# A change to a kernel

A Trainium2 kernel in Tile for eight cores. Each change is traced through the code before it is run; then its result is given, and at the end why.

## The reference

~~~python
import numpy as np
import jax
import jax.numpy as jnp
def _softmax(x, axis=-1):
    return jax.nn.softmax(x, axis=axis)
def _gelu(x):
    return jax.nn.gelu(x, approximate=True)
def _silu(x):
    return jax.nn.silu(x)
def _sigmoid(x):
    return jax.nn.sigmoid(x)
def _layernorm(x, axis=-1, eps=1e-5):
    m = jnp.mean(x, axis=axis, keepdims=True)
    v = jnp.var(x, axis=axis, keepdims=True)
    return (x - m) / jnp.sqrt(v + eps)
def _scatter_add(tgt, idx, src, axis=0):
    return tgt.at[idx].add(src)
def _segment_sum(src, seg, n):
    return jax.ops.segment_sum(src, seg, n)
kernel_name = 'mk_conv_preact_d1_conv_nhwc192_6e5b9d'
def setup_float32(seed: int = 0):
    np.random.seed(seed)
    _w = jnp.asarray
    def _rec_inputs():
        import jax
        import jax.numpy as jnp
        _gk = jax.random.key(0)
        x = -4.65e-05 + 0.9999 * jax.random.normal(jax.random.fold_in(_gk, 1), (4, 256, 256, 192), jnp.float32)
        return x
    x = _rec_inputs()
    def _L0_conv_setup():
        import jax, jax.numpy as jnp
        import numpy as np
        WS = 8
        DR = 2
        HD = 32
        NHEAD = 6
        C = 192
        SHIFT = WS // 2
        DP = WS // DR
        NQ = WS * WS
        NK = DP * DP
        def _rel_index():
            coords = np.array([[i, j] for i in range(WS) for j in range(WS)])
            idx = coords[:, None, :] - coords[None, :, :] + WS - 1
            idx = idx[:, :WS * WS // DR // DR, :]
            return idx
        def _shift_mask(nh, nw):
            p, r, s = (WS, DR, WS - SHIFT)
            m = np.zeros((nh, nw, p, p, p // r, p // r), dtype=bool)
            m[-1, :, :s, :, s // r:, :] = True
            m[-1, :, s:, :, :s // r, :] = True
            m[:, -1, :, :s, :, s // r:] = True
            m[:, -1, :, s:, :, :s // r] = True
            return m.reshape(1, 1, nh * nw, p * p, (p // r) ** 2)
        key = jax.random.key(0)
        ks = jax.random.split(key, 10)
        d = {}
        d['x'] = jax.random.normal(ks[0], (4, 256, 256, C), dtype=jnp.float32)
        sc = C ** (-0.5)
        d['Wq'] = jax.random.normal(ks[1], (C, C), dtype=jnp.float32) * sc
        d['bq'] = jax.random.normal(ks[2], (C,), dtype=jnp.float32) * 0.01
        d['Wk'] = jax.random.normal(ks[3], (C, C), dtype=jnp.float32) * sc
        d['bk'] = jax.random.normal(ks[4], (C,), dtype=jnp.float32) * 0.01
        d['Wv'] = jax.random.normal(ks[5], (C, C), dtype=jnp.float32) * sc
        d['bv'] = jax.random.normal(ks[6], (C,), dtype=jnp.float32) * 0.01
        d['Wo'] = jax.random.normal(ks[7], (C, C), dtype=jnp.float32) * sc
        d['bo'] = jax.random.normal(ks[8], (C,), dtype=jnp.float32) * 0.01
        d['rel_table'] = jax.random.normal(ks[9], (NHEAD, 2 * WS - 1, 2 * WS - 1), dtype=jnp.float32) * 0.02
        return d
    _L0_conv_all = _L0_conv_setup()
    _L0_conv_in = {k: v for k, v in _L0_conv_all.items() if k in ('Wq', 'bq', 'Wk', 'bk', 'Wv', 'bv', 'Wo', 'bo', 'rel_table', )}
    del _L0_conv_all
    return {
        "x": x,
        "L0_conv_Wq": _L0_conv_in["Wq"],
        "L0_conv_bq": _L0_conv_in["bq"],
        "L0_conv_Wk": _L0_conv_in["Wk"],
        "L0_conv_bk": _L0_conv_in["bk"],
        "L0_conv_Wv": _L0_conv_in["Wv"],
        "L0_conv_bv": _L0_conv_in["bv"],
        "L0_conv_Wo": _L0_conv_in["Wo"],
        "L0_conv_bo": _L0_conv_in["bo"],
        "L0_conv_rel_table": _L0_conv_in["rel_table"],
    }
def reference_float32(x, L0_conv_Wq, L0_conv_bq, L0_conv_Wk, L0_conv_bk, L0_conv_Wv, L0_conv_bv, L0_conv_Wo, L0_conv_bo, L0_conv_rel_table):
    import jax
    import jax.numpy as jnp
    def _L0_conv_ref(x, Wq, bq, Wk, bk, Wv, bv, Wo, bo, rel_table):
        import jax, jax.numpy as jnp
        import numpy as np
        WS = 8
        DR = 2
        HD = 32
        NHEAD = 6
        C = 192
        SHIFT = WS // 2
        DP = WS // DR
        NQ = WS * WS
        NK = DP * DP
        def _rel_index():
            coords = np.array([[i, j] for i in range(WS) for j in range(WS)])
            idx = coords[:, None, :] - coords[None, :, :] + WS - 1
            idx = idx[:, :WS * WS // DR // DR, :]
            return idx
        def _shift_mask(nh, nw):
            p, r, s = (WS, DR, WS - SHIFT)
            m = np.zeros((nh, nw, p, p, p // r, p // r), dtype=bool)
            m[-1, :, :s, :, s // r:, :] = True
            m[-1, :, s:, :, :s // r, :] = True
            m[:, -1, :, :s, :, s // r:] = True
            m[:, -1, :, s:, :, :s // r] = True
            return m.reshape(1, 1, nh * nw, p * p, (p // r) ** 2)
        b, H, W, c = x.shape
        nh, nw = (H // WS, W // WS)
        x = jnp.roll(x, (-SHIFT, -SHIFT), axis=(1, 2))
        xw = x.reshape(b, nh, WS, nw, WS, c).transpose(0, 1, 3, 2, 4, 5)
        xd = xw.reshape(b, nh, nw, DP, DR, DP, DR, c).max(axis=(4, 6))
        xq = xw.reshape(b, nh * nw, NQ, c)
        xd = xd.reshape(b, nh * nw, NK, c)
        q = (xq @ Wq + bq).reshape(b, nh * nw, NQ, NHEAD, HD).transpose(3, 0, 1, 2, 4)
        k = (xd @ Wk + bk).reshape(b, nh * nw, NK, NHEAD, HD).transpose(3, 0, 1, 2, 4)
        v = (xd @ Wv + bv).reshape(b, nh * nw, NK, NHEAD, HD).transpose(3, 0, 1, 2, 4)
        scale = HD ** (-0.5)
        attn = jnp.einsum('hbwpc,hbwqc->hbwpq', q * scale, k)
        idx = _rel_index()
        bias = rel_table[:, idx[:, :, 0], idx[:, :, 1]]
        attn = attn + bias[:, None, None]
        mask = jnp.asarray(_shift_mask(nh, nw))
        attn = jnp.where(mask, -jnp.inf, attn)
        probs = jax.nn.softmax(attn, axis=-1)
        out = jnp.einsum('hbwpq,hbwqc->hbwpc', probs, v)
        out = out.transpose(1, 2, 3, 0, 4).reshape(b, nh * nw, NQ, NHEAD * HD)
        out = out @ Wo + bo
        out = out.reshape(b, nh, nw, WS, WS, c).transpose(0, 1, 3, 2, 4, 5).reshape(b, H, W, c)
        out = jnp.roll(out, (SHIFT, SHIFT), axis=(1, 2))
        return out
    def _gn(v, G=32, eps=1e-5):
        B_, H_, W_, C_ = v.shape
        g = v.reshape(B_, H_, W_, G, C_ // G)
        m = jnp.mean(g, axis=(1, 2, 4), keepdims=True)
        s = jnp.var(g, axis=(1, 2, 4), keepdims=True)
        return ((g - m) / jnp.sqrt(s + eps)).reshape(v.shape)
    def _ln_c(v, eps=1e-6):
        m = jnp.mean(v, axis=-1, keepdims=True)
        s = jnp.var(v, axis=-1, keepdims=True)
        return (v - m) / jnp.sqrt(s + eps)
    def _ln_t(v, eps=1e-5):
        m = jnp.mean(v, axis=-1, keepdims=True)
        s = jnp.var(v, axis=-1, keepdims=True)
        return (v - m) / jnp.sqrt(s + eps)
    def _to_tokens(v):
        B_, H_, W_, C_ = v.shape
        return v.reshape(B_, H_ * W_, C_)
    def _from_tokens(t, like):
        return t.reshape(like.shape)
    x = x + _L0_conv_ref(_gn(x), L0_conv_Wq, L0_conv_bq, L0_conv_Wk, L0_conv_bk, L0_conv_Wv, L0_conv_bv, L0_conv_Wo, L0_conv_bo, L0_conv_rel_table)
    return x
_drawn_inputs = setup_float32
def setup_float32(seed=0):
    import zlib
    import numpy as np
    out = dict(_drawn_inputs(seed))
    spreads = {}
    factors = {'L0_conv_bq': 54.664,
     'L0_conv_bk': 64.0,
     'L0_conv_bv': 7.232,
     'L0_conv_bo': 7.412,
     'L0_conv_rel_table': 8.0}
    for name, (base, spread) in spreads.items():
        noise = np.random.default_rng([zlib.crc32(name.encode()), seed]).standard_normal(out[name].shape)
        drawn = base * np.exp(spread * noise) if base else spread * noise
        out[name] = jnp.asarray(drawn.astype(out[name].dtype))
    for name, factor in factors.items():
        out[name] = (out[name] * factor).astype(out[name].dtype)
    return out
def setup_inputs():
    return {k: jnp.asarray(v).astype(jnp.bfloat16) for k, v in setup_float32(0).items()}
def reference(**inputs):
    out = reference_float32(**{k: v.astype(jnp.float32) for k, v in inputs.items()})
    return jax.tree.map(lambda v: v.astype(jnp.bfloat16), out)
~~~

## The kernel

This version passes the check below.

~~~python
import ml_dtypes
import numpy as np
from concourse import bass, mybir
from concourse.kernels.custom_comms.operand import get_peer_info
from concourse.libnrt import PhysicalAddress, logical_to_physical_core_id
BF = mybir.dt.bfloat16
F32 = mybir.dt.float32
ET = mybir.EngineType
ACTF = mybir.ActivationFunctionType
ALU = mybir.AluOpType
AX = mybir.AxisListType
NB = 4
LA = 13
XB = 17
GORD = (0, 1, 2, 3, 7, 4, 5, 6)
NG = 32
SCALE = 32.0 ** -0.5
def input_shard_spec():
    return {}
def rank_pa(arm, r):
    return PhysicalAddress.from_phys(logical_to_physical_core_id(arm.logical - arm.logical % 8 + r))
def row_parts(gr):
    if gr < 7:
        return [(32 * gr + 4, 0, 32)]
    return [(228, 0, 28), (0, 28, 4)]
def host_consts():
    bf = ml_dtypes.bfloat16
    c = {}
    p = np.arange(128)
    g = np.arange(32)
    vm = np.zeros((128, 96), np.float32)
    for h in range(3):
        vm[(p % 64) // 16 == h, h * 32:(h + 1) * 32] = 1
    km = np.concatenate([p[:, None] // 32 == np.arange(4)[None], p[:, None] % 64 // 32 == np.arange(2)[None]], 1).astype(np.float32)
    ga = np.zeros((128, 256), np.float32)
    ga[:32, 0:128] = p[None] // 6 == g[:, None]
    ga[:32, 128:256] = (128 + p[None] % 64) // 6 == g[:, None]
    c["f"] = np.concatenate([vm, km, p[:, None] % 32 == 0, ga], 1).astype(np.float32)
    col = np.arange(64)
    sel = np.zeros((128, 8, 64), np.float32)
    for w in range(8):
        sel[((col % 16) // 4) * 32 + w * 4 + col % 4, w, col] = 1
    t = np.arange(64)
    j, i = t // 8, t % 8
    kn = np.arange(16)
    j2, i2 = kn // 4, kn % 4
    mrow = ((i[:, None] < 4) != (i2[None] < 2)) * -1e30
    mcol = ((j[:, None] < 4) != (j2[None] < 2)) * -1e30
    mr = np.tile(mrow, (2, 6))
    mc = np.tile(mcol, (2, 6))
    mr[:64] = 0
    c["b"] = np.concatenate([np.eye(128), np.ones((128, 32)), mr, sel.reshape(128, 512)], 1).astype(bf)
    tab = np.zeros((8, 128, 96), np.float32)
    tab[7] = mc
    c["mcol"] = tab.astype(bf)
    return c
def kernel(tc, ins, outs):
    nc = tc.nc
    out = outs[0]
    x = ins["x"]
    W = {n: ins["L0_conv_W" + n] for n in "qkvo"}
    B = {n: ins["L0_conv_b" + n] for n in "qkvo"}
    rel = ins["L0_conv_rel_table"]
    hc = {k: nc.inline_tensor(v, name="c_" + k) for k, v in host_consts().items()}
    pid = nc.partition_id()
    is0 = pid == 0
    with (
        tc.sbuf_pool(name="const", bufs=1) as cp,
        tc.sbuf_pool(name="x", bufs=XB) as xp,
        tc.sbuf_pool(name="work", bufs=2) as wp,
        tc.psum_pool(name="gram", bufs=1) as gp,
        tc.psum_pool(name="ps", bufs=7) as sp,
    ):
        cb = cp.tile([128, 768], BF, name="cb")
        cf = cp.tile([128, 359], F32, name="cf")
        mcol = cp.tile([128, 96], BF, name="mcol")
        ident, ones, mrow, selw = cb[:, 0:128], cb[:, 128:160], cb[:, 160:256], cb[:, 256:768]
        vmask, kmask, sel4 = cf[:, 0:96], cf[:, 96:102], cf[:, 102:103]
        gTA, gTB = cf[0:32, 103:231], cf[0:32, 231:359]
        qTA = cp.tile([128, 16, 64], BF, name="qTA")
        qTB = cp.tile([128, 8, 64], BF, name="qTB")
        Kbd = cp.tile([128, 6, 256], BF, name="Kbd")
        Vbd = [cp.tile([128, 16, 96], BF, name=f"Vbd{i}") for i in range(2)]
        P = [cp.tile([128, 8, 2, 64], BF, name="P")] * 2
        aT = [cp.tile([97, 2, 1024], BF, name="aT")] * 2
        osb = [cp.tile([128, 1536], BF, name=f"osb{i}") for i in range(2)]
        land = [cp.tile([128, 7, 1536], BF, name=f"land{i}") for i in range(NB)]
        smine = [cp.tile([32, 2], F32, name=f"smine{i}") for i in range(4)]
        sall = [cp.tile([32, 8, 2], F32, name=f"sall{i}") for i in range(4)]
        xdB = [cp.tile([128, 2, 2, 64], BF, name=f"xdB{i}") for i in range(2)]
        half = cp.tile([32, 1], F32, name="half")
        xg = {}
        def load(G, eng, eng2=None, eng3=None):
            eng2, eng3 = eng2 or eng, eng3 or eng
            b, g = divmod(G, 8)
            t = xp.tile([128, 8, 192], BF, name="xg", tag="xg")
            xg[G] = t
            tf = t[:].rearrange("p j c -> p (j c)")
            c0 = pid * 32
            c1 = ((pid + 1) % 8) * 32
            parts = row_parts(GORD[g])
            if len(parts) == 1:
                r0 = parts[0][0]
                xr = x[b].rearrange("h w c -> (h w) c")[bass.ds(c0 + (r0 * 256 + 4), 32 * 256)].rearrange("(h w j) c -> h w j c", h=32, j=8)
                eng.dma_start(out=tf[:, 0:768], in_=xr[:, 0:4, 0:4, :].rearrange("h w j c -> w h (j c)"))
                eng2.dma_start(out=tf[0:96, 768:1536], in_=xr[:, 0:3, 4:8, :].rearrange("h w j c -> w h (j c)"))
                eng3.dma_start(out=tf[96:128, 768:1536], in_=x[b, r0:r0 + 32, bass.ds(c1, 4), :].rearrange("h j c -> h (j c)"))
                return
            for r0, lo, n in parts:
                xr = x[b, r0:r0 + n]
                for w in range(3):
                    (eng, eng2)[w % 2].dma_start(out=tf[w * 32 + lo:w * 32 + lo + n], in_=xr[:, bass.ds(c0 + 4 + 8 * w, 8), :].rearrange("h j c -> h (j c)"))
                eng3.dma_start(out=tf[96 + lo:96 + lo + n, 0:768], in_=xr[:, bass.ds(c0 + 28, 4), :].rearrange("h j c -> h (j c)"))
                eng3.dma_start(out=tf[96 + lo:96 + lo + n, 768:1536], in_=xr[:, bass.ds(c1, 4), :].rearrange("h j c -> h (j c)"))
        wA = cp.tile([128, 640], BF, name="wA")
        wB = cp.tile([128, 640], BF, name="wB")
        woA = cp.tile([97, 192], BF, name="woA")
        woB = cp.tile([96, 192], BF, name="woB")
        braw = cp.tile([128, 6], BF, name="braw")
        brev = cp.tile([64, 6, 16], BF, name="brev")
        with tc.manual_schedule():
            nc.scalar.dma_start(out=cb[:], in_=hc["b"][:, :])
            for G in range(8):
                load(G, nc.sync, nc.sync, nc.gpsimd)
            nc.gpsimd.memset(half[:], -0.5)
            nc.gpsimd.memset(P[0][:, :, :, 48:64], 0.0)
            nc.gpsimd.memset(aT[0][96:97, 0], 1.0)
            for i in range(2):
                nc.gpsimd.memset(xdB[i][:], 0.0)
            nc.gpsimd.dma_start(out=cf[:], in_=hc["f"][:, :])
            for o, n in ((0, "q"), (192, "k"), (448, "v")):
                nc.gpsimd.dma_start(out=wA[:, o:o + 192], in_=W[n][0:128, :])
                for u in range(2):
                    nc.gpsimd.dma_start(out=wB[u * 64:u * 64 + 64, o:o + 192], in_=W[n][128:192, :])
            nc.vector.memset(braw[:], 0.0)
            for k, n in enumerate("qk"):
                nc.gpsimd.dma_start(out=braw[:, 2 * k:2 * k + 1], in_=B[n][0:128].rearrange("(p o) -> p o", o=1), allow_slow_non_contiguous=True)
                for u in range(2):
                    nc.gpsimd.dma_start(out=braw[u * 64:u * 64 + 64, 2 * k + 1:2 * k + 2], in_=B[n][128:192].rearrange("(p o) -> p o", o=1),
                                        allow_slow_non_contiguous=True)
            nc.gpsimd.dma_start(out=braw[0:96, 4:6], in_=B["v"].rearrange("(c p) -> p c", p=96), allow_slow_non_contiguous=True)
            for h in range(6):
                for kk in range(2):
                    nc.sync.dma_start(
                        out=brev[:, h, kk * 8:(kk + 1) * 8],
                        in_=bass.AP(rel[:].tensor, rel[:].offset + h * 225 + (kk + 6) * 15, [[1, 8], [15, 8], [1, 8]]),
                        allow_slow_non_contiguous=True)
            load(8, nc.sync)
            load(9, nc.sync)
            for G in range(10, XB):
                load(G, nc.sync)
            nc.gpsimd.dma_start(out=mcol[:], in_=hc["mcol"][bass.ds(pid, 1)].rearrange("o p f -> (o p) f"))
            nc.gpsimd.dma_start(out=woA[96:97, :], in_=B["o"].rearrange("(o d) -> o d", o=1))
            nc.gpsimd.dma_start(out=woA[0:96, :], in_=W["o"][0:96, :])
            nc.gpsimd.dma_start(out=woB[:], in_=W["o"][96:192, :])
        ball = cp.tile([128, 6], F32, name="ball")
        bias2 = cp.tile([128, 2, 2, 4, 96], BF, name="bias2")
        def late_consts():
            for w in (wA, wB):
                nc.vector.tensor_copy(out=w[:, 384:448], in_=w[:, 320:384])
            nc.vector.tensor_scalar(out=ball[:, 0:2], in0=braw[:, 0:2], scalar1=SCALE, scalar2=None, op0=ALU.mult)
            nc.vector.tensor_copy(out=ball[:, 2:6], in_=braw[:, 2:6])
        def bias_tiles():
            bias = wp.tile([64, 6, 16], BF, name="bias", tag="bias", bufs=1)
            for kn in range(16):
                j2, i2 = divmod(kn, 4)
                kr = 15 - (i2 * 4 + j2)
                nc.scalar.activation(out=bias[:, :, kn:kn + 1], in_=brev[:, :, kr:kr + 1], func=ACTF.Copy)
            return bias
        def bias_done(bias):
            bps = sp.tile([128, 512], F32, name="bps", tag="ps")
            for w2 in range(2):
                nc.tensor.matmul(out=bps[64 * w2:64 * w2 + 64, 0:96], lhsT=ident[0:64, 0:64],
                                 rhs=bias[:].rearrange("p h k -> p (h k)"), start=True, stop=True)
            nc.scalar.activation(out=bias2[:, 0].rearrange("p s a f -> p (s a) f"), in_=bps[:, 0:96].unsqueeze(1).to_broadcast([128, 8, 96]), func=ACTF.Copy)
            nc.gpsimd.tensor_tensor(out=bias2[:, 0, 1, 2:4, :], in0=bias2[:, 0, 1, 2:4, :], in1=mcol[:].unsqueeze(1).to_broadcast([128, 2, 96]), op=ALU.add)
        def wrap_bias():
            nc.gpsimd.tensor_copy(out=bias2[:, 1], in_=bias2[:, 0])
            rb = bias2[:, 1].rearrange("p s (a o) f -> p (s a) o f", o=2)[:, :, 1, :]
            nc.gpsimd.tensor_tensor(out=rb, in0=rb, in1=mrow.unsqueeze(1).to_broadcast([128, 4, 96]), op=ALU.add)
        gram, Wf, bvec, xT, xd = {}, {}, {}, {}, {}
        def bank(name):
            return sp.tile([128, 512], F32, name=name, tag="ps")
        def bankh(name):
            return sp.tile([128, 1024], BF, name=name, tag="ps")
        sqs, fold = {}, {}
        def squares(G, eng=None):
            sqs[G] = wp.tile([128, 1536], BF, name="sq", tag="sq")
            xf = xg[G][:].rearrange("p j c -> p (j c)")
            if eng == "act":
                nc.scalar.activation(out=sqs[G][:], in_=xf, func=ACTF.Square)
                return
            (eng or nc.gpsimd).tensor_tensor(out=sqs[G][:], in0=xf, in1=xf, op=ALU.mult)
        def sums(G):
            b, g = divmod(G, 8)
            if g == 0:
                gram[b] = gp.tile([128, 512], F32, name="gram", tag="gram")
            gm = gram[b]
            sq = sqs[G]
            xf = xg[G][:].rearrange("p j c -> p (j c)")
            for v, (t, c0) in enumerate(((xf, 0), (sq[:], 192))):
                for j in range(8):
                    q = j % 4
                    nc.tensor.matmul(out=gm[q * 32:q * 32 + 32, c0:c0 + 192], lhsT=ones, rhs=t[:, j * 192:(j + 1) * 192],
                                     start=(g == 0 and v == 0 and j < 4), stop=(g == 7 and v == 1 and j >= 4), skip_group_check=True)
        def stats_red(b):
            gm = gram[b]
            red = fold[b] = wp.tile([128, 2, 32], F32, name="red", tag="red")
            nc.vector.tensor_reduce(out=red[:].rearrange("p s g -> p (s g)"), in_=gm[:, 0:384].rearrange("p (g f) -> p g f", f=6),
                                    axis=AX.X, op=ALU.add)
        def stats_send(cc, b):
            red = fold[b]
            ps = bank("ps")
            for v in range(2):
                nc.tensor.matmul(out=ps[0:32, v:v + 1], lhsT=red[:, v, :], rhs=sel4,
                                 start=(v == 0), stop=(v == 1), skip_group_check=True)
            nc.vector.tensor_copy(out=smine[b][:], in_=ps[0:32, 0:2])
            cc.remote_dma_broadcast_einops(sall[b][:], smine[b][:], remote_sem=cc.sems[2 * NB + 1 + b], repeat="R p f -> S p R f")
            cc.wait_inc(cc.sems[2 * NB + 1 + b], 16, acquire=[sall[b][:]])
        def fold1(b):
            n = 6.0 * 65536.0
            mv = wp.tile([32, 2], F32, name="mv", tag="mv")
            nc.vector.tensor_reduce(out=mv[:], in_=sall[b][:].rearrange("p r f -> p f r"), axis=AX.X, op=ALU.add)
            rm = wp.tile([32, 2], F32, name="rm", tag="rm")
            msq = wp.tile([32, 1], F32, name="msq", tag="msq")
            nc.vector.tensor_scalar(out=rm[:, 1:2], in0=mv[:, 0:1], scalar1=-1.0 / n, scalar2=None, op0=ALU.mult)
            nc.vector.tensor_tensor(out=msq[:], in0=rm[:, 1:2], in1=rm[:, 1:2], op=ALU.mult)
            nc.vector.scalar_tensor_tensor(out=msq[:], in0=mv[:, 1:2], scalar=1.0 / n, in1=msq[:], op0=ALU.mult, op1=ALU.subtract)
            nc.vector.tensor_scalar(out=msq[:], in0=msq[:], scalar1=0.0, scalar2=1e-5, op0=ALU.max, op1=ALU.add)
            nc.gpsimd.tensor_tensor(out=rm[:, 0:1], in0=msq[:], in1=half[:], op=ALU.pow)
            fold[b] = rm
        def fold2(b):
            rm = fold[b]
            ps = bank("ps2")
            nc.tensor.matmul(out=ps[:, 0:2], lhsT=gTA, rhs=rm[:], start=True, stop=False, skip_group_check=True)
            nc.tensor.matmul(out=ps[:, 2:4], lhsT=gTB, rhs=rm[:], start=False, stop=True, skip_group_check=True)
            ch = wp.tile([128, 2, 2], F32, name="ch", tag="ch")
            nc.vector.tensor_copy(out=ch[:].rearrange("p k s -> p (k s)"), in_=ps[:, 0:4])
            wf = wp.tile([128, 2, 640], BF, name="wf", tag="wf")
            for k, w in enumerate((wA, wB)):
                nc.vector.tensor_scalar(out=wf[:, k, 0:192], in0=w[:, 0:192], scalar1=ch[:, k, 0:1], scalar2=SCALE, op0=ALU.mult, op1=ALU.mult)
                nc.vector.tensor_scalar(out=wf[:, k, 192:640], in0=w[:, 192:640], scalar1=ch[:, k, 0:1],
                                        scalar2=None, op0=ALU.mult)
            hl = wp.tile([128, 2, 2], BF, name="hl", tag="hl")
            nc.vector.tensor_copy(out=hl[:, :, 0], in_=ch[:, :, 1])
            nc.vector.tensor_tensor(out=hl[:, :, 1], in0=ch[:, :, 1], in1=hl[:, :, 0], op=ALU.subtract)
            nc.vector.tensor_scalar(out=hl[:, 1, :], in0=hl[:, 1, :], scalar1=0.5, scalar2=None, op0=ALU.mult)
            fold[b] = wf, hl
        def fold3(b):
            wf, hl = fold[b]
            pb = bank("pb")
            jobs = [(0, 128, 0, 0)] + [(128, 192, 64 * u, 2) for u in range(2)] + [(192, 320, 0, 4)]
            jobs += [(320, 448, 0, 6), (448, 544, 0, 8), (544, 640, 0, 10)]
            for n, (c0, c1, lo, o) in enumerate(jobs):
                for k in range(2):
                    nc.tensor.matmul(out=pb[lo:lo + c1 - c0, o:o + 2], lhsT=wf[:, k, c0:c1], rhs=hl[:, k, :],
                                     start=(n == 0 and k == 0), stop=(n == len(jobs) - 1 and k == 1), skip_group_check=True)
            bb = wp.tile([128, 6], F32, name="bb", tag="bb")
            bv = wp.tile([128, 6], F32, name="bv", tag="bv")
            nc.vector.tensor_reduce(out=bb[:, 0:4], in_=pb[:, 0:8].rearrange("p (m u) -> p m u", u=2), axis=AX.X, op=ALU.add)
            nc.vector.tensor_reduce(out=bb[0:96, 4:6], in_=pb[0:96, 8:12].rearrange("p (m u) -> p m u", u=2), axis=AX.X, op=ALU.add)
            nc.vector.tensor_tensor(out=bv[:, 0:4], in0=bb[:, 0:4], in1=ball[:, 0:4], op=ALU.add)
            nc.vector.tensor_tensor(out=bv[0:96, 4:6], in0=bb[0:96, 4:6], in1=ball[0:96, 4:6], op=ALU.add)
            Wf[b], bvec[b] = wf, bv
        def nrow(G):
            return 8
        xTB = {}
        def pool2(dst, src, nj, ni, wst):
            if ni == 8:
                v = src.rearrange("p j (g f u) -> p j g f u", g=2, u=2)
                nc.vector.tensor_tensor(out=dst.rearrange("p g (j f) -> p j g f", j=nj), in0=v[:, :, :, :, 0], in1=v[:, :, :, :, 1], op=ALU.max)
            else:
                v = src.rearrange("p j (h g w i u) -> p j h g w i u", h=2, g=2, w=8, u=2)
                d = dst.rearrange("p g (j w h i) -> p g j w h i", j=nj, w=8, h=2)
                for h in range(2):
                    for g in range(2):
                        nc.vector.tensor_tensor(out=d[:, g, :, :, h, :], in0=v[:, :, h, g, :, :, 0], in1=v[:, :, h, g, :, :, 1], op=ALU.max)
        def t_A(G):
            xT[G] = wp.tile([128, 1024], BF, name="xT", tag="xT")
            xd[G] = wp.tile([128, 2, 128], BF, name="xd", tag="xd")
            tp = bankh("tp")
            for j in range(8):
                nc.tensor.transpose(out=tp[:, j * 128:(j + 1) * 128], in_=xg[G][:, j, 0:128], identity=ident)
            nc.scalar.activation(out=xT[G][:], in_=tp[:], func=ACTF.Copy)
        def pool_A(G):
            m1 = wp.tile([128, 4, 128], BF, name="m1", tag="m1", bufs=1)
            v = xT[G][:].rearrange("p (j u f) -> p j u f", u=2, f=128)
            nc.vector.tensor_tensor(out=m1[:], in0=v[:, :, 0, :], in1=v[:, :, 1, :], op=ALU.max)
            pool2(xd[G][:], m1[:], 4, nrow(G), None)
        def t_B(G):
            xTB[G] = wp.tile([128, 512], BF, name="xTB", tag="xTB")
            tp = bankh("tpb")
            for j in range(4):
                for q in range(2):
                    nc.tensor.transpose(out=tp[64 * q:64 * q + 64, j * 128:(j + 1) * 128], in_=xg[G][:, q * 4 + j, 128:192], identity=ident)
            nc.scalar.activation(out=xTB[G][:], in_=tp[:, 0:512], func=ACTF.Copy)
        def pool_B(G):
            m1 = wp.tile([128, 2, 128], BF, name="m1b", tag="m1b")
            v = xTB[G][:].rearrange("p (j u f) -> p j u f", u=2, f=128)
            nc.vector.tensor_tensor(out=m1[:], in0=v[:, :, 0, :], in1=v[:, :, 1, :], op=ALU.max)
            for q in range(2):
                pool2(xdB[G % 2][64 * q:64 * q + 64, :, q, :], m1[64 * q:64 * q + 64], 2, nrow(G), None)
        qb = {}
        def q_main(G):
            wf, bv = Wf[G // 8], bvec[G // 8]
            qb = [bank("qp") for _ in range(2)]
            for h in range(2):
                nc.tensor.matmul(out=qb[h][:], lhsT=wf[:, 0, 0:128], rhs=xT[G][:, h * 512:(h + 1) * 512], start=True, stop=False, skip_group_check=True)
            for h in range(2):
                nc.tensor.matmul(out=qb[h][:], lhsT=wf[64 * h:64 * h + 64, 1, 0:128], rhs=xTB[G][64 * h:64 * h + 64, :],
                                 start=False, stop=True, skip_group_check=True)
            for h in range(2):
                nc.scalar.activation(out=qTA[:].rearrange("p w (a i) -> p a w i", i=8)[:, h * 4:(h + 1) * 4],
                                     in_=qb[h][:].rearrange("p (a w i) -> p a w i", w=16, i=8), func=ACTF.Identity, bias=bv[:, 0:1])
        def q_rest(G):
            wf, bv = Wf[G // 8], bvec[G // 8]
            qb = [bank("qr") for _ in range(2)]
            xa = xT[G][:].rearrange("p (j w u i) -> p u j w i", w=8, u=2, i=8)
            xb = xTB[G][:].rearrange("p (j w u i) -> p u j w i", w=8, u=2, i=8)
            for q in range(2):
                for h in range(2):
                    nc.tensor.matmul(out=qb[q][64 * h:64 * h + 64, 0:256], lhsT=wf[:, 0, 128:192], rhs=xa[:, h, 4 * q:4 * q + 4],
                                     start=True, stop=False, skip_group_check=True)
            for h in range(2):
                for q in range(2):
                    nc.tensor.matmul(out=qb[q][64 * h:64 * h + 64, 0:256], lhsT=wf[64 * q:64 * q + 64, 1, 128:192],
                                     rhs=xb[64 * q:64 * q + 64, h], start=False, stop=True, skip_group_check=True)
            for q in range(2):
                nc.scalar.activation(out=qTB[:].rearrange("p w (a i) -> p a w i", i=8)[:, 4 * q:4 * q + 4],
                                     in_=qb[q][:, 0:256].rearrange("p (a w i) -> p a w i", w=8, i=8), func=ACTF.Identity, bias=bv[:, 1:2])
        def keys(G):
            b, u = G // 8, G % 2
            wf, bv = Wf[b], bvec[b]
            kp = bank("kp")
            src = (xd[G][:].rearrange("p g k -> p (g k)"), xdB[u][:].rearrange("p g q k -> p (g q k)"))
            for c in range(2):
                for k in range(2):
                    nc.tensor.matmul(out=kp[:, c * 256:(c + 1) * 256], lhsT=wf[:, k, 192 + c * 128:320 + c * 128], rhs=src[k],
                                     start=(c == 0 and k == 0), stop=(c == 1 and k == 1), skip_group_check=True)
            kT = wp.tile([128, 2, 256], BF, name="kT", tag="kT", bufs=1)
            for c in range(2):
                nc.scalar.activation(out=kT[:, c, :], in_=kp[:, c * 256:(c + 1) * 256], func=ACTF.Identity, bias=bv[:, 2 + c:3 + c])
            kTs[G] = kT
        kTs = {}
        def kmasked(G):
            kT = kTs[G]
            for c, h0, h1 in ((0, 0, 4), (1, 4, 6)):
                nc.gpsimd.tensor_tensor(out=Kbd[:, h0:h1], in0=kT[:, c].unsqueeze(1).to_broadcast([128, h1 - h0, 256]),
                                        in1=kmask[:, h0:h1].unsqueeze(2).to_broadcast([128, h1 - h0, 256]), op=ALU.mult)
        vt = {}
        def vtok(G):
            b, u = G // 8, G % 2
            wf = Wf[b]
            vp = bank("vt")
            for g in range(2):
                for k in range(2):
                    nc.tensor.matmul(out=vp[:, g * 192:(g + 1) * 192],
                                     lhsT=xd[G][:, g, :] if k == 0 else xdB[u][:, g].rearrange("p q k -> p (q k)"),
                                     rhs=wf[:, k, 448:640], start=(g == 0 and k == 0), stop=(g == 1 and k == 1), skip_group_check=True)
            vt[G] = wp.tile([128, 2, 192], BF, name="vt", tag="vt", bufs=1)
            nc.scalar.activation(out=vt[G][:].rearrange("p g d -> p (g d)"), in_=vp[:, 0:384], func=ACTF.Copy)
        def vals(G, w4):
            u = G % 2
            vp = bank("vp")
            for w in range(4):
                g, w8 = divmod(w4 * 4 + w, 8)
                for c in range(2):
                    nc.tensor.matmul(out=vp[64 * c:64 * c + 64, w * 96:(w + 1) * 96], lhsT=selw[:, w8 * 64:(w8 + 1) * 64],
                                     rhs=vt[G][:, g, c * 96:(c + 1) * 96], start=(w == 0), stop=(w == 3), skip_group_check=True)
            vps[w4] = vp
        vps = {}
        def vmasked(G, w4):
            u = G % 2
            vp = vps[w4]
            nc.vector.tensor_tensor(out=Vbd[u][:, w4 * 4:w4 * 4 + 4, :], in0=vp[:, 0:384].rearrange("p (w d) -> p w d", d=96),
                                    in1=vmask.unsqueeze(1).to_broadcast([128, 4, 96]), op=ALU.mult)
        Ss = {}
        def kw(lo, hi, h0, h1, w):
            g, w8 = divmod(w, 8)
            return Kbd[lo:hi, h0:h1].rearrange("p h (g j w i) -> p h g j w i", g=2, j=4, w=8)[:, :, g, :, w8, :]
        def scores(G, s):
            g = G % 8
            u = G % 2
            S = Ss[G, s] = bank("S")
            for w2 in range(2):
                lo, hi = 64 * w2, 64 * w2 + 64
                nc.tensor.matmul(out=S[lo:hi, 0:384], lhsT=ident[:, lo:hi], rhs=bias2[:, int(GORD[g] == 7), s],
                                 start=True, stop=False, skip_group_check=True)
            for a in range(4):
                for w2 in range(2):
                    w = (s * 4 + a) * 2 + w2
                    nc.tensor.matmul(out=S[64 * w2:64 * w2 + 64, a * 96:a * 96 + 64], lhsT=qTA[:, w, :], rhs=kw(0, 128, 0, 4, w),
                                     start=False, stop=False, skip_group_check=True)
            for a in range(4):
                for w2 in range(2):
                    lo, hi = 64 * w2, 64 * w2 + 64
                    nc.tensor.matmul(out=S[lo:hi, a * 96 + 64:a * 96 + 96], lhsT=qTB[lo:hi, s * 4 + a, :],
                                     rhs=kw(lo, hi, 4, 6, (s * 4 + a) * 2 + w2), start=False, stop=(a == 3), skip_group_check=True)
        def smax(G, s):
            S = Ss[G, s]
            nm = wp.tile([128, 24], BF, name="nm", tag="nm")
            nc.vector.tensor_reduce(out=nm[:], in_=S[:, 0:384].rearrange("p (h k) -> p h k", k=16), axis=AX.X, op=ALU.max, negate=True)
            Ss[G, s, 1] = nm
        def expo(G, s):
            u = G % 2
            S, nm = Ss[G, s], Ss[G, s, 1]
            nc.tensor.matmul(out=S[:, 0:384], lhsT=ident, rhs=nm[:].unsqueeze(2).to_broadcast([128, 24, 16]),
                             start=False, stop=True, skip_group_check=True)
            nc.scalar.activation(out=P[u][:, s * 4:(s + 1) * 4, :, 0:48], in_=S[:, 0:384].rearrange("p (a c f) -> p a c f", a=4, c=2), func=ACTF.Exp)
        def norm(G, s):
            u = G % 2
            Ph = P[u][:, s * 4:(s + 1) * 4, :, 0:48].rearrange("p a c (h k) -> p (a c) h k", k=16)
            sm = wp.tile([128, 8, 3], F32, name="smt", tag="smt")
            nc.vector.tensor_reduce(out=sm[:], in_=Ph, axis=AX.X, op=ALU.add)
            rs = wp.tile([128, 8, 3], F32, name="rs", tag="rs")
            nc.vector.reciprocal(out=rs[:], in_=sm[:])
            Ss[G, s, 2] = rs
        def normalize(G, s):
            u = G % 2
            rs = Ss[G, s, 2]
            Ph = P[u][:, s * 4:(s + 1) * 4, :, 0:48].rearrange("p a c (h k) -> p (a c) h k", k=16)
            nc.gpsimd.tensor_tensor(out=Ph, in0=Ph, in1=rs[:].unsqueeze(3).to_broadcast([128, 8, 3, 16]), op=ALU.mult)
        PT = {}
        def ptrans(G):
            u = G % 2
            tp = bankh("ptp")
            for a in range(8):
                nc.tensor.transpose(out=tp[:, a * 128:(a + 1) * 128], in_=P[u][:, a].rearrange("p c f -> p (c f)"), identity=ident)
            PT[G] = tp
        def ptcopy(G):
            tp = PT[G]
            PT[G] = wp.tile([128, 8, 128], BF, name="PT", tag="PT", bufs=1)
            nc.vector.tensor_copy(out=PT[G][:].rearrange("p a f -> p (a f)"), in_=tp[:])
        def pv(G, s):
            b, u, ni = G // 8, G % 2, nrow(G)
            bv = bvec[b]
            ap = [bank("ap") for _ in range(2)]
            for wl in range(8):
                w = s * 8 + wl
                a, w2 = divmod(w, 2)
                for c in range(2):
                    nc.tensor.matmul(out=ap[c][0:96, wl * 64:(wl + 1) * 64], lhsT=Vbd[u][64 * c:64 * c + 64, w, :],
                                     rhs=PT[G][64 * c:64 * c + 64, a, 64 * w2:64 * w2 + 64], start=True, stop=True)
            for c in range(2):
                nc.scalar.activation(out=aT[u][0:96, c].rearrange("p (a w i) -> p a w i", w=16, i=ni)[:, :, s * 8:(s + 1) * 8, :],
                                     in_=ap[c][0:96, :].rearrange("p (w a i) -> p a w i", w=8, i=ni), func=ACTF.Identity, bias=bv[0:96, 4 + c:5 + c])
        def proj(G, jj):
            u = G % 2
            fp = bank("fp")
            for q in range(2):
                j = jj * 2 + q
                nc.tensor.matmul(out=fp[:, q * 192:(q + 1) * 192], lhsT=aT[u][0:97, 0, j * 128:(j + 1) * 128], rhs=woA[:],
                                 start=(q == 0), stop=False, skip_group_check=True)
                nc.tensor.matmul(out=fp[:, q * 192:(q + 1) * 192], lhsT=aT[u][0:96, 1, j * 128:(j + 1) * 128], rhs=woB,
                                 start=False, stop=(q == 1), skip_group_check=True)
            fps[jj] = fp
        fps = {}
        def resid(G, jj):
            u = G % 2
            fp = fps[jj]
            nc.vector.tensor_tensor(out=osb[u][:, jj * 384:(jj + 1) * 384], in0=fp[:, 0:384],
                                    in1=xg[G][:, jj * 2:jj * 2 + 2, :].rearrange("p j c -> p (j c)"), op=ALU.add)
        def send(cc, G):
            L = land[G % NB]
            recv, cdone = cc.sems[G % NB], cc.sems[2 * NB]
            for arm in tc.SwitchCoreId([ET.Pool], n=128):
                r = arm.logical % 8
                if r == 0:
                    cc.wait_entry_barrier(synchronizes=[])
                    if NB <= G + 1 < NG:
                        N = G + 1
                        if N > NB:
                            cc.wait_inc(cdone, 7, block_collective=True)
                        for rr in range(1, 8):
                            info = get_peer_info(arm.pa, rank_pa(arm, rr))
                            m = 1 << (info.peer_dma_mask.bit_length() - 1)
                            cc.remote_sem_update(cc.sems[NB + N % NB], pid=info.peer_pid, routing_id=info.peer_routing_id,
                                                 dma_engine_mask=m, release=[land[N % NB][:]], local_sem=cdone)
                    tot = sum(get_peer_info(rank_pa(arm, rr), arm.pa).peer_dma_mask.bit_count() for rr in range(1, 8))
                    cc.wait_inc(recv, tot, acquire=[L[:]])
                    if G == NG - 1:
                        cc.wait_inc(cdone, 7, block_collective=True)
                else:
                    info = get_peer_info(arm.pa, rank_pa(arm, 0))
                    if G >= NB:
                        cc.wait_inc(cc.sems[NB + G % NB], 1, block_collective=True)
                    cc.remote_dma(L[:, r - 1], osb[G % 2][:], remote_sem=recv, pid=info.peer_pid,
                                  routing_id=info.peer_routing_id, dma_engine_mask=info.peer_dma_mask)
        def stores(G):
            b, g = divmod(G, 8)
            L, S = land[G % NB], osb[G % 2]
            ro, wo, hr = 256 * 192, 1536, 32 * 192
            parts = row_parts(GORD[g])
            def st(row, col, dims, src):
                o = out[b, row]
                nc.sync.dma_start(out=bass.AP(o.tensor, o.offset + col * 192, dims), in_=src, cond=is0, cond_hint=False)
            for row, lo, n in parts:
                if len(parts) == 1:
                    st(row, 4, [[wo, 4], [ro, 32], [1, wo]], S[:])
                    for r in range(1, 7):
                        st(row, 32 * r + 4, [[wo, 4], [ro, 32], [1, wo]], L[:, r - 1])
                    st(row, 228, [[wo, 3], [ro, 32], [1, wo]], L[0:96, 6])
                else:
                    for w in range(4):
                        p0 = w * 32 + lo
                        nr = 7 if w < 3 else 6
                        st(row, 4 + 8 * w, [[ro, n], [1, wo]], S[p0:p0 + n])
                        st(row, 36 + 8 * w, [[ro, n], [hr, nr], [1, wo]], L[p0:p0 + n, 0:nr])
                st(row, 252, [[ro, n], [1, 768]], L[96 + lo:96 + lo + n, 6, 0:768])
                st(row, 0, [[ro, n], [1, 768]], L[96 + lo:96 + lo + n, 6, 768:1536])
        with tc.collective(replica_groups=[list(range(8))], shared_outs=[t[:] for t in land] + [t[:] for t in sall],
                           sems=2 * NB + 1 + 4) as cc:
            def on(f, G, *a):
                if 0 <= G < NG:
                    f(G, *a)
            def early(s):
                return [8 + 2 * (s + 2), 9 + 2 * (s + 2)] if s <= 0 else [s + LA]
            def step(s):
                S1, S2, S3 = s + 1, s + 2, s + 3
                fb, fr = divmod(s + LA - 8, 8)
                if not (0 < fb < 4):
                    fr = -1
                if s >= 1:
                    on(load, s + XB - 1, nc.sync)
                if s == 0:
                    wrap_bias()
                if fr == 0:
                    stats_red(fb)
                if fr == 2:
                    fold1(fb)
                if S3 >= 2:
                    on(t_A, S3)
                on(scores, S1, 0)
                on(smax, S1, 0)
                on(scores, S1, 1)
                on(smax, S1, 1)
                if fr == 0:
                    stats_send(cc, fb)
                on(ptrans, s)
                on(ptcopy, s)
                on(keys, S2)
                on(kmasked, S2)
                if fr == 2:
                    fold2(fb)
                if S3 >= 2:
                    on(pool_A, S3)
                on(q_main, S2)
                on(expo, S1, 0)
                on(expo, S1, 1)
                on(norm, S1, 0)
                on(normalize, S1, 0)
                on(pv, s, 0)
                on(vals, S1, 0)
                on(vmasked, S1, 0)
                on(vals, S1, 1)
                on(vmasked, S1, 1)
                for G in early(s):
                    on(sums, G)
                on(norm, S1, 1)
                on(normalize, S1, 1)
                for G in early(s + 1):
                    if s >= 0:
                        on(squares, G)
                on(pv, s, 1)
                on(vals, S1, 2)
                on(vmasked, S1, 2)
                on(vals, S1, 3)
                on(vmasked, S1, 3)
                if S3 >= 2:
                    on(t_B, S3)
                if fr == 2:
                    fold3(fb)
                on(q_rest, S2)
                on(vtok, S2)
                if S3 >= 2:
                    on(pool_B, S3)
                if s < 0:
                    for G in early(s + 1):
                        squares(G, nc.vector if G % 2 else None)
                for jj in range(4):
                    on(proj, s, jj)
                    on(resid, s, jj)
            with tc.manual_schedule():
                for G in range(8):
                    squares(G, nc.vector)
                    sums(G)
                    if G == 3:
                        t_B(0)
                    if G == 5:
                        t_A(0)
                    if G == 6:
                        pool_B(0)
                        pool_A(0)
                stats_red(0)
                stats_send(cc, 0)
                t_B(1)
                t_A(1)
                late_consts()
                bias = bias_tiles()
                fold1(0)
                fold2(0)
                pool_B(1)
                fold3(0)
                bias_done(bias)
                pool_A(1)
                squares(8)
                squares(9, nc.vector)
                for s in range(-2, NG):
                    step(s)
                    if s >= 0:
                        send(cc, s)
                        if s >= 1:
                            stores(s - 1)
                stores(NG - 1)
~~~

## The check

Each version is built for the chip and then run in the instruction-level simulator with its race detector on. The run must end, and the outputs must be finite and agree with the reference within bounds. A version can fail by a data race, a semaphore race, a deadlock, NaN or inf, wrong values, a read of memory that it has not written, or a refusal by the build. The simulator fills memory that was never written with NaN and refuses most reads of bytes that still belong to an earlier tile. Tile gives a tile its slot at its first write; tiles of one tag take their slots in the order in which the code first writes them, while other ready work may be reordered; a deadlock over slots is found when the kernel is built.

## Change 1, to the kernel above

~~~diff
--- before.py
+++ after.py
@@ -378,19 +378,19 @@
         def kw(lo, hi, h0, h1, w):
             g, w8 = divmod(w, 8)
             return Kbd[lo:hi, h0:h1].rearrange("p h (g j w i) -> p h g j w i", g=2, j=4, w=8)[:, :, g, :, w8, :]
-        def scores(G, s):
-            g = G % 8
-            u = G % 2
-            S = Ss[G, s] = bank("S")
-            for w2 in range(2):
-                lo, hi = 64 * w2, 64 * w2 + 64
-                nc.tensor.matmul(out=S[lo:hi, 0:384], lhsT=ident[:, lo:hi], rhs=bias2[:, int(GORD[g] == 7), s],
-                                 start=True, stop=False, skip_group_check=True)
+        def preload(G):
+            for s in range(2):
+                Ss[G, s] = bank("S")
+                nc.scalar.activation(out=Ss[G, s][:, 0:384], in_=bias2[:, int(GORD[G % 8] == 7), s].rearrange("p a f -> p (a f)"), func=ACTF.Copy)
+        def scores_main(G, s):
+            S = Ss[G, s]
             for a in range(4):
                 for w2 in range(2):
                     w = (s * 4 + a) * 2 + w2
                     nc.tensor.matmul(out=S[64 * w2:64 * w2 + 64, a * 96:a * 96 + 64], lhsT=qTA[:, w, :], rhs=kw(0, 128, 0, 4, w),
                                      start=False, stop=False, skip_group_check=True)
+        def scores_rest(G, s):
+            S = Ss[G, s]
             for a in range(4):
                 for w2 in range(2):
                     lo, hi = 64 * w2, 64 * w2 + 64
@@ -494,6 +494,10 @@
             def st(row, col, dims, src):
                 o = out[b, row]
                 nc.sync.dma_start(out=bass.AP(o.tensor, o.offset + col * 192, dims), in_=src, cond=is0, cond_hint=False)
+            if len(parts) == 2:
+                for row, lo, n in parts:
+                    for w in range(4):
+                        st(row, 4 + 8 * w, [[ro, n], [1, wo]], S[w * 32 + lo:w * 32 + lo + n])
             for row, lo, n in parts:
                 if len(parts) == 1:
                     st(row, 4, [[wo, 4], [ro, 32], [1, wo]], S[:])
@@ -504,7 +508,6 @@
                     for w in range(4):
                         p0 = w * 32 + lo
                         nr = 7 if w < 3 else 6
-                        st(row, 4 + 8 * w, [[ro, n], [1, wo]], S[p0:p0 + n])
                         st(row, 36 + 8 * w, [[ro, n], [hr, nr], [1, wo]], L[p0:p0 + n, 0:nr])
                 st(row, 252, [[ro, n], [1, 768]], L[96 + lo:96 + lo + n, 6, 0:768])
                 st(row, 0, [[ro, n], [1, 768]], L[96 + lo:96 + lo + n, 6, 768:1536])
@@ -528,11 +531,14 @@
                     stats_red(fb)
                 if fr == 2:
                     fold1(fb)
+                on(preload, S1)
                 if S3 >= 2:
                     on(t_A, S3)
-                on(scores, S1, 0)
+                on(scores_main, S1, 0)
+                on(scores_main, S1, 1)
+                on(scores_rest, S1, 0)
                 on(smax, S1, 0)
-                on(scores, S1, 1)
+                on(scores_rest, S1, 1)
                 on(smax, S1, 1)
                 if fr == 0:
                     stats_send(cc, fb)
~~~

### Trace

**1. Hunks in order.**
- Hunk 1: `scores` is split into `preload`, `scores_main` and `scores_rest`. The identity matmul of `bias2` with `start=True` becomes a ScalarE Copy of `bias2` into `S[:, 0:384]` (tag "ps", 7 bufs). Every later matmul on S has `start=False`.
- Hunks 2 and 3: in `stores`, the two-part case issues its `S[p0:p0+n]` stores ahead of the L stores.
- Hunk 4: `preload(S1)` runs before `t_A(S3)`. The step then runs main 0, main 1, rest 0, smax 0, rest 1, smax 1.

**2. Legality of the new Copy.** `bias2` is `[128, 2, 2, 4, 96]` BF. `bias2[:, i, s]` is [128,4,96], and the rearrange gives [128,384]. The output `S[:, 0:384]` is F32, 1536 bytes, inside one 2 KiB bank. ScalarE may write PSUM with a 4-byte dtype, so the operand is legal. Writer before reader: `bias_done(bias)` fills `bias2[:, 0]` before `step(-2)`, and the first `preload(0)` is in step -1. Index 1 is first used at G=4, where GORD is 7; `wrap_bias()` runs in step 0. Both come before their reads.

**3. Order on the S bank.** The Copy, the q/k matmuls, `smax`, the `nm` matmul and Exp all use tile S, so the tracked dependencies put them in sequence. The rest matmuls follow both mains, and S0 and S1 are different banks. No unordered access is seen.

**4. Question: what do the `start=False` matmuls do to the seed?** The Trainium skill's PSUM page says ScalarE writes neither set nor clear the written bits. A matmul without first_mm adds where the bit is set and overwrites where it is clear. The old `start=True` matmul both cleared and set bits on columns 0:384. Now the bits are whatever the previous tenant of the bank left, so the tenants must be found.

**5. Tenants before the loop.** First writes of tag "ps", counted in code order:
- 0 tpb(0), 1 tp(0), 2 stats ps, 3 tpb(1), 4 tp(1), 5 ps2, 6 pb, 7 bps.
- Step -2: 8 kp, 9 and 10 qp, 11 and 12 qr, 13 vt.
- Step -1: 14 S(0,0), 15 S(0,1).

With seven slots taken in rotation, S(0,0) inherits number 7, bps. Its matmul is `out=bps[64*w2:64*w2+64, 0:96] ... start=True`. first_mm clears the whole 2 KiB bank on those quadrants and sets bits only for columns 0:96. Columns 96:384 are therefore clear. S(0,1) inherits kp, whose 0:512 is all set, so it adds correctly.

**6. First trip, S(0,0).** For a=0, columns 0:64 and 64:96 have bits set, so bias plus scores results. For a=1, columns 96:160 are clear: the `scores_main` matmul overwrites the copied bias and sets the bits. Columns 160:192 are overwritten by `scores_rest`. a=2 and a=3 go the same way. The `nm` matmul in `expo` then adds normally, so Exp sees q·k minus the maximum with no relative bias for six of eight windows.

**7. Second trip, G=1.** Step -1 continues: 16 tp, 17 kp, 18 and 19 qp, 20 to 23 vp, 24 tpb, 25 and 26 qr, 27 vt. Step 0 starts with S at 28 and 29, which inherit 21 and 22, both vp. Each vp has `start=(w == 0)` for each c and then covers 0:384 over all four quadrants, so the bits are set. G=1 keeps its bias.

**8. Middle trip, steady state.** From step 0 to step 29, a step ends with qr, qr, vt, fp, fp, fp, fp. That is exactly seven tiles, so the next S0 and S1 inherit the two qr banks. The extras of `stats_send`, `fold2` and `fold3` all come before qr and do not shift this. qr writes `qb[q][64*h:64*h+64, 0:256]` with `start=True`, then accumulates on 0:256. Columns 256:384 stay clear in all quadrants. For every G from 2 to 31, both s: the last two heads of a=2 (256:288) and all six heads of a=3 (288:384) lose the seed. The last trip, G=31, is the same.

**9. If the slot choice differs from plain rotation.** Which free slot Tile takes is not printed beyond the first-write order. Other tenants are no safer: bf16 transposes (tp, ptp, tpb) clear bits and set none, and ap writes 96 partitions, leaving quadrant 3 with older bits. A set of banks that are all good for 64 S tiles would need vp, kp, vt, qp or fp every time, and nothing in the code pins that.

**10. Size of the error.** The lost seed includes the relative bias, whose table std is about 0.02·8 = 0.16, and the masks. `wrap_bias` adds `mrow` to odd a, so a=3 loses its -1e30 row mask on wrap groups. On core 7 `mcol` is in s=1, a=2:4, so a=3 and part of a=2 lose the column mask. Eight of sixteen keys that should have probability 0 then take part in the softmax. The values stay finite, since S holds plain scores and the maximum is taken from that same S. No NaN source arises.

**11. Slot pressure.** Two S tiles are held until Exp, as before; the order becomes S, S, tp, ptp, kp, qp, qp. In steps with `stats_send`, ps makes the second qp the eighth tile, and it reuses the first S slot, which needs Exp of S0. That Exp follows `q_main` in code.

**12. Correction to step 11.** The slot is not necessarily S0's: tp is released by t_A's Copy, issued earlier, and a freed slot serves. In an `fr == 2` step, ps2 likewise leaves tp, kp or ptp free ahead of it. A strict-rotation stall cannot be the rule here: the old order (tp, S, S, ps, ptp, kp, qp, qp) avoided it by place, but allocation is described as from a free pool. With that, steps 5 to 8 hold whenever slots come back in turn, and step 9 covers other orders.

**13. Stores.** The moved loop uses `parts`, `S` and `st`, all defined above it. Its rows and columns 4+8w are disjoint from L's 36+8w, 252 and 0. `osb[G % 2]` is still read within the same `stores` call, so later overwrites are tracked alike.

**14. Weighing.** The seed written by ScalarE is lost wherever the previous tenant left bits clear. That gives finite but wrong attention, with masks dropped, on most groups. A slot deadlock is a lesser possibility, resting on unseen allocation. The forecast is wrong values.

Verdict before the run: it gives wrong values (chance of passing: 4 in 100).

### Result

The version gave wrong values.

~~~text
AssertionError: relative error 2.813801e-02 > 2e-2
assert 0.028138008885007924 < 0.02
~~~

## Trying a fix

Steps 4 to 8 found it: the 0.0281 relative error against 2e-2 fits seeds overwritten where the bits are clear. A repair can set the bits over 0:384 and keep other tenants' `start=True` off those banks. Two banks reserved for S supply both.

~~~diff
--- before.py
+++ after.py
@@ -70,5 +70,5 @@
         tc.sbuf_pool(name="work", bufs=2) as wp,
         tc.psum_pool(name="gram", bufs=1) as gp,
-        tc.psum_pool(name="ps", bufs=7) as sp,
+        tc.psum_pool(name="ps", bufs=5) as sp,
     ):
         cb = cp.tile([128, 768], BF, name="cb")
@@ -379,7 +379,10 @@
             g, w8 = divmod(w, 8)
             return Kbd[lo:hi, h0:h1].rearrange("p h (g j w i) -> p h g j w i", g=2, j=4, w=8)[:, :, g, :, w8, :]
+        Sbank = [gp.tile([128, 512], F32, name=f"S{i}", tag=f"S{i}") for i in range(2)]
         def preload(G):
             for s in range(2):
-                Ss[G, s] = bank("S")
+                Ss[G, s] = Sbank[s]
+                if G == 0:
+                    nc.tensor.matmul(out=Sbank[s][:, 0:384], lhsT=ident, rhs=cb[:, 384:768], start=True, stop=True, skip_group_check=True)
                 nc.scalar.activation(out=Ss[G, s][:, 0:384], in_=bias2[:, int(GORD[G % 8] == 7), s].rearrange("p a f -> p (a f)"), func=ACTF.Copy)
         def scores_main(G, s):
~~~

One matmul per bank sets all bits on 0:384 before the first Copy, which replaces its data. Every later matmul there has `start=False`, so the bits stay set and the seed is added. Banks total 1 + 2 + 5 = 8. At most two of the remaining "ps" tiles are live together, so five slots should not deadlock. The remaining risk is that a ScalarE write disturbs the simulated bits. Chance of passing: 85 in 100.

The patched version passed the check.

The run confirms that the ScalarE seed survives once S has banks of its own and a matmul has set their bits on 0:384; the patched version was not run on a chip. Banks of its own are one way and not the only one: a `start=True` matmul over 0:384 ahead of every seed Copy would set the bits on any bank. The patch cures the fault and keeps the ScalarE seed, the split scores and the moved stores. It gives up two of the seven "ps" slots, and each seed Copy must wait for the Exp of the previous group on its bank. The code shows no other tile seeded this way.

## Why change 1 failed

The rule is on the Trainium skill's PSUM page: ScalarE writes neither set nor clear `has_written`, and a matmul without `first_mm` overwrites wherever the bit is clear. Before the change, the `ident` matmul with `start=True` wrote the seed and set the bits on 0:384 for every S tile. A chip would be harmed too, since the page describes these bits as measured on silicon.

The trace in hindsight. The forecast was right, and by the real cause. Steps 4 and 8 decided it: the seed depends on inherited bits, and qr leaves 256:384 clear. Recounting confirms tiles 0 to 7 before the loop, S(0,0) on bps, S(0,1) on kp, S(1) on vp at 21 and 22, and qr from G=2, if slots come back in turn. The slot order is not printed, so qr as the tenant stays inferred.

Step 9 is false in one point: its list of good tenants leaves out S itself, whose own matmuls set all of 0:384. The patched version rests on exactly that tenant. Step 9 also leaves out that eight `start=True` matmuls leave quadrants 0 to 2 of an ap bank set only at 448:512. Step 10 counts too few keys in one place: on core 7's wrap groups the window at s=1, a=3, `w2` = 1 carries both masks, so there twelve of the sixteen keys should have probability 0.

The first run reached the comparison, so the stall raised in step 11 and withdrawn in step 12 did not occur. The patched version ran to its end with five "ps" slots.

To carry over. When a `start=True` matmul that puts a seed other than zero into a PSUM tile is replaced by a ScalarE or VectorE write, and the matmuls that follow have `start=False`, list the columns and quadrants whose `has_written` bits each possible previous tenant of that bank leaves set.
